# A change to a kernel

A Trainium2 kernel in Tile for eight cores. Each change is traced through the code before it is run; then its result is given, and at the end why.

## The inputs

From the reference program:

~~~python
kernel_name = 'mk_seq_preln_d1_jaxref_r4_49629d'
~~~

The reference program's inputs, by name, type and shape, before any split over the cores:

~~~text
L0_attn_x: bfloat16 [16, 512, 256]
L0_attn_wq: bfloat16 [256, 256]
L0_attn_bq: bfloat16 [256]
L0_attn_wk: bfloat16 [256, 256]
L0_attn_bk: bfloat16 [256]
L0_attn_wv: bfloat16 [256, 256]
L0_attn_bv: bfloat16 [256]
L0_attn_wbeta: bfloat16 [256, 16]
L0_attn_bbeta: bfloat16 [16]
L0_attn_wo: bfloat16 [256, 256]
L0_attn_bo: bfloat16 [256]
L0_attn_w1: bfloat16 [256, 1024]
L0_attn_b1: bfloat16 [1024]
L0_attn_w2: bfloat16 [1024, 256]
L0_attn_b2: bfloat16 [256]
L0_attn_ln1_scale: bfloat16 [256]
L0_attn_ln2_scale: bfloat16 [256]
L0_ffn_weight: bfloat16 [256, 256]
L0_ffn_disha: bfloat16 [64, 256]
~~~

## The kernel

This version passes the check below.

~~~python
import numpy as np
import ml_dtypes
import concourse.bass as bass
import concourse.tile as tile
from concourse import mybir
from concourse.kernels.custom_comms import mesh
BF = mybir.dt.bfloat16
F32 = mybir.dt.float32
I32 = mybir.dt.int32
AF = mybir.ActivationFunctionType
OP = mybir.AluOpType
AX = mybir.AxisListType
P = 128
MAGIC = float(0x5F3759DF)
LAG = 12.0
def input_shard_spec():
    return {"L0_attn_x": (("core_a", "core_b", "hbm"), None, None)}
def _consts():
    p = np.arange(P)
    c = np.zeros((P, 672), np.float32)
    c[:, 0:128] = np.eye(P)
    c[0, 128:256] = 1.0
    t = np.arange(32)
    c[:, 256:288] = (p[:, None] % 32 <= t[None, :]).astype(np.float32)
    c[:, 288:416] = (p[:, None] // 16 == p[None, :] // 16).astype(np.float32)
    tt = np.arange(16)
    c[:, 416:672] = -(tt[None, :] <= tt[:, None]).astype(np.float32).reshape(1, 256)
    f = np.zeros((P, 2), np.float32)
    f[:, 0] = (p % 32 < 16).astype(np.float32)
    f[:, 1] = (p % 32 >= 16).astype(np.float32)
    return c.astype(ml_dtypes.bfloat16), f
def kernel(tc, ins, outs):
    nc = tc.nc
    out = outs[0]
    x = ins["L0_attn_x"]
    g = {k[3:]: v for k, v in ins.items()}
    cb, cf = _consts()
    cb_d = nc.inline_tensor(cb)
    cf_d = nc.inline_tensor(cf)
    U4, H = 4, 16
    UO = (0, 2, 1, 3)
    NS = U4 * H
    from contextlib import ExitStack
    with ExitStack() as es:
        W = es.enter_context(tc.tile_pool(name="w", bufs=1))
        S = es.enter_context(tc.tile_pool(name="s", bufs=2))
        S1 = es.enter_context(tc.tile_pool(name="s1", bufs=1))
        S4 = es.enter_context(tc.tile_pool(name="s4", bufs=4))
        PB = es.enter_context(tc.tile_pool(name="pb", bufs=7, space=bass.MemoryType.PSUM))
        PZ = es.enter_context(tc.tile_pool(name="pz", bufs=1, space=bass.MemoryType.PSUM))
        def bank(dt=F32):
            n = 512 if dt == F32 else 1024
            return PB.tile([P, n], dt, name="bank", tag="bank")
        warm = W.tile([P, 1], F32, name="warm")
        nc.vector.memset(warm[:], 0.0)
        nc.scalar.activation(out=warm[:], in_=warm[:], func=AF.Gelu_apprx_tanh)
        xs = []
        for s in range(2):
            xt = W.tile([P, U4, 256], BF, name=f"x{s}")
            for b in range(2):
                (nc.sync if b == 0 else nc.scalar).dma_start(out=xt[:, 2 * b:2 * b + 2, :], in_=x[b, 256 * s:256 * s + 256].rearrange("(i p) d -> p i d", p=P))
            xs.append(xt)
            if s == 0:
                cst = W.tile([P, 672], BF, name="cst")
                nc.sync.dma_start(out=cst[:], in_=cb_d[:])
                wraw = W.tile([P, 2, 784], BF, name="wraw")
                lnb = W.tile([P, 14], BF, name="lnb")
                nc.scalar.dma_start(out=lnb[:, 0:2], in_=g["attn_ln1_scale"].rearrange("(k p) -> p k", p=P))
                for nm, o, n in (("attn_wq", 0, 256), ("attn_wk", 256, 256), ("attn_wv", 512, 256), ("attn_wbeta", 768, 16)):
                    nc.sync.dma_start(out=wraw[:, :, o:o + n], in_=g[nm].rearrange("(k p) n -> p k n", p=P))
        ident = cst[:, 0:128]
        onesrow = cst[:, 128:256]
        cmask = cst[:, 256:288]
        dmask = cst[:, 288:416]
        tmask = cst[:, 416:672]
        brow = W.tile([P, 528], BF, name="brow")
        brow2 = W.tile([P, 512], BF, name="brow2")
        nc.vector.memset(brow[:].bitcast(F32), 0.0)
        nc.gpsimd.memset(brow2[:], 0.0)
        for nm, o, n in (("attn_bk", 0, 256), ("attn_bv", 256, 256), ("attn_bbeta", 512, 16)):
            nc.scalar.dma_start(out=brow[0:1, o:o + n], in_=g[nm].rearrange("(o n) -> o n", o=1))
        nc.scalar.dma_start(out=lnb[:, 12:14], in_=g["attn_bq"].rearrange("(k p) -> p k", p=P))
        csf = W.tile([P, 2], F32, name="csf")
        nc.scalar.dma_start(out=csf[:], in_=cf_d[:])
        nc.scalar.dma_start(out=lnb[:, 2:4], in_=g["attn_ln2_scale"].rearrange("(k p) -> p k", p=P))
        nc.scalar.dma_start(out=lnb[:, 4:12], in_=g["attn_b1"].rearrange("(m p) -> p m", p=P))
        for nm, o in (("attn_bo", 0), ("attn_b2", 256)):
            nc.scalar.dma_start(out=brow2[0:1, o:o + 256], in_=g[nm].rearrange("(o n) -> o n", o=1))
        wo = W.tile([P, 2, 256], BF, name="wo")
        nc.sync.dma_start(out=wo[:], in_=g["attn_wo"].rearrange("(k p) n -> p k n", p=P))
        w1 = W.tile([P, 2, 1024], BF, name="w1")
        nc.sync.dma_start(out=w1[:], in_=g["attn_w1"].rearrange("(k p) n -> p k n", p=P))
        w2 = W.tile([P, 8, 256], BF, name="w2")
        nc.sync.dma_start(out=w2[:], in_=g["attn_w2"].rearrange("(k p) n -> p k n", p=P))
        wf = W.tile([P, 2, 256], BF, name="wf")
        nc.sync.dma_start(out=wf[:], in_=g["ffn_weight"].rearrange("(k p) n -> p k n", p=P))
        dsh = W.tile([P, 256], BF, name="dsh")
        nc.sync.dma_start(out=dsh[0:64, :], in_=g["ffn_disha"][:, :])
        nc.sync.dma_start(out=dsh[64:128, :], in_=g["ffn_disha"][:, :])
        lnf = W.tile([P, 14], F32, name="lnf")
        nc.vector.tensor_copy(out=lnf[:, 0:2], in_=lnb[:, 0:2])
        wqkv = W.tile([P, 2, 784], BF, name="wqkv")
        perm = lambda t_, o: t_[:, o:o + 16]
        for k in range(2):
            nc.vector.tensor_scalar(out=wqkv[:, k, 0:768], in0=wraw[:, k, 0:768], scalar1=lnf[:, k:k + 1], scalar2=None, op0=OP.mult)
            nc.vector.tensor_scalar(out=wqkv[:, k, 768:784].rearrange("p (j g q) -> p g j q", j=4, g=2), in0=wraw[:, k, 768:784].rearrange("p (g j q) -> p g j q", g=2, j=4), scalar1=lnf[:, k:k + 1], scalar2=None, op0=OP.mult)
        bbs = W.tile([P, 16], BF, name="bbs")
        nc.vector.tensor_copy(out=bbs[:].rearrange("p (j g q) -> p g j q", j=4, g=2), in_=brow[:, 512:528].rearrange("p (g j q) -> p g j q", g=2, j=4))
        nc.vector.tensor_copy(out=lnf[:, 2:14], in_=lnb[:, 2:14])
        Tbd = W.tile([P, NS, 128], BF, name="Tbd")
        Gbd = W.tile([P, NS, 128], BF, name="Gbd")
        Pbs = [W.tile([P, NS, 128], BF, name=f"Pb{s}") for s in range(2)]
        for t_ in (Gbd, Tbd, Pbs[0], Pbs[1]):
            nc.gpsimd.memset(t_[:].rearrange("p n t -> p (n t)").bitcast(F32), 0.0)
        def rsqrt(xin, n, tag, iters=2):
            y = S.tile([P, n], F32, name="rs_y" + tag)
            t = S.tile([P, n], F32, name="rs_t" + tag)
            nc.vector.tensor_scalar(out=y[:].bitcast(I32), in0=xin.bitcast(I32), scalar1=-0.5, scalar2=MAGIC, op0=OP.mult, op1=OP.add)
            for _ in range(iters):
                nc.vector.tensor_tensor(out=t[:], in0=xin, in1=y[:], op=OP.mult)
                nc.vector.scalar_tensor_tensor(out=t[:], in0=t[:], scalar=-0.5, in1=y[:], op0=OP.mult, op1=OP.mult)
                nc.vector.scalar_tensor_tensor(out=y[:], in0=t[:], scalar=1.5, in1=y[:], op0=OP.add, op1=OP.mult)
            return y
        state = {}
        pz = PZ.tile([P, 64], F32, name="pz")
        def front(s):
            mv = S.tile([P, U4, 2], F32, name="mv")
            for u in range(U4):
                st = S4.tile([P, 6], F32, name="st")
                nc.vector.bn_stats(out=st[:], in_=xs[s][:, u, :])
                nc.vector.bn_aggr(out=mv[:, u, :], in_=st[:])
            ve = S.tile([P, 2, U4], F32, name="ve")
            nc.vector.tensor_scalar(out=ve[:, 0, :], in0=mv[:, :, 1], scalar1=1e-5, scalar2=None, op0=OP.add)
            nc.vector.tensor_scalar(out=ve[:, 1, :], in0=mv[:, :, 1], scalar1=1.0 + 1e-6, scalar2=1e-11, op0=OP.mult, op1=OP.add)
            rs2 = rsqrt(ve[:].rearrange("p a u -> p (a u)"), 2 * U4, "a")
            rstd, rc = rs2[:, 0:U4], rs2[:, U4:2 * U4]
            x1 = W.tile([P, U4, 256], BF, name=f"x1_{s}")
            h = S1.tile([P, U4, 256], BF, name="h")
            for u in range(U4):
                nc.vector.tensor_scalar(out=h[:, u, :], in0=xs[s][:, u, :], scalar1=mv[:, u, 0:1], scalar2=rc[:, u:u + 1], op0=OP.subtract, op1=OP.mult)
                nc.gpsimd.tensor_scalar(out=x1[:, u, :], in0=xs[s][:, u, :], scalar1=mv[:, u, 0:1], scalar2=rstd[:, u:u + 1], op0=OP.subtract, op1=OP.mult)
            yield 1.5
            hT = S1.tile([P, 2, 512], BF, name="hT")
            for k in range(2):
                pt = bank(BF)
                for u in range(U4):
                    nc.tensor.transpose(pt[:, u * 128:(u + 1) * 128], h[:, u, k * 128:(k + 1) * 128], ident)
                nc.scalar.copy(out=hT[:, k, :], in_=pt[:, 0:512])
            yield 2
            KV = W.tile([P, U4, 2, 256], BF, name=f"KV{s}")
            ss = S.tile([P, U4, H], F32, name="ss")
            for u in range(U4):
                p1 = bank()
                for k in range(2):
                    nc.tensor.matmul(p1[:], lhsT=hT[:, k, u * 128:(u + 1) * 128], rhs=wqkv[:, k, 256:768], start=(k == 0), stop=False)
                nc.tensor.matmul(p1[:], lhsT=onesrow, rhs=brow[:, 0:512], start=False, stop=True)
                nc.scalar.copy(out=KV[:, u, :, :].rearrange("p a e -> p (a e)"), in_=p1[:])
                ksq = S.tile([P, 256], BF, name="ksq")
                nc.scalar.activation(out=ksq[:], in_=p1[:, 0:256], func=AF.Square)
                nc.vector.tensor_reduce(out=ss[:, u, :], in_=ksq[:].rearrange("p (h e) -> p h e", e=16), axis=AX.X, op=OP.add)
            yield 4
            pbt = bank()
            for u in range(U4):
                sl = slice(u * 16, u * 16 + 16)
                for k in range(2):
                    nc.tensor.matmul(pbt[:, sl], lhsT=hT[:, k, u * 128:(u + 1) * 128], rhs=wqkv[:, k, 768:784], start=(k == 0), stop=False)
                nc.tensor.matmul(pbt[:, sl], lhsT=onesrow, rhs=bbs[:], start=False, stop=True)
            bt = S.tile([P, NS], F32, name="bt")
            nc.scalar.activation(out=bt[:], in_=pbt[:, 0:64], func=AF.Tanh, scale=0.5)
            beta = S.tile([P, NS], BF, name="beta")
            nc.vector.tensor_scalar(out=beta[:], in0=bt[:], scalar1=0.5, scalar2=0.5, op0=OP.mult, op1=OP.add)
            ssf = ss[:].rearrange("p u h -> p (u h)")
            yk = rsqrt(ssf, NS, "k")
            nk = S.tile([P, U4, H], F32, name="nk")
            nkf = nk[:].rearrange("p u h -> p (u h)")
            nc.vector.tensor_tensor(out=nkf, in0=ssf, in1=yk[:], op=OP.mult)
            nc.vector.tensor_scalar(out=nkf, in0=nkf, scalar1=1e-6, scalar2=None, op0=OP.add)
            nc.vector.reciprocal(out=nkf, in_=nkf)
            for u in range(U4):
                kv_ = KV[:, u, 0, :].rearrange("p (h e) -> p h e", e=16)
                nc.vector.tensor_tensor(out=kv_, in0=kv_, in1=nk[:, u, :].unsqueeze(2).broadcast_to([P, H, 16]), op=OP.mult)
            yield 5
            KQT = W.tile([P, 2, 2, 512], BF, name=f"KQT{s}")
            KTm = S1.tile([P, 2, 2, 512], BF, name="KTm")
            for gi in range(2):
                pq = bank()
                for k in range(2):
                    nc.tensor.matmul(pq[:], lhsT=wqkv[:, k, gi * 128:(gi + 1) * 128], rhs=hT[:, k, :], start=(k == 0), stop=(k == 1))
                nc.scalar.activation(out=KQT[:, gi, 1, :], in_=pq[:], func=AF.Identity, bias=lnf[:, 12 + gi:13 + gi])
            pt = bank(BF)
            for gi in range(2):
                for u in range(U4):
                    nc.tensor.transpose(pt[:, gi * 512 + u * 128:gi * 512 + (u + 1) * 128], KV[:, u, 0, gi * 128:(gi + 1) * 128], ident)
            nc.scalar.copy(out=KQT[:, :, 0, :], in_=pt[:].rearrange("p (g n) -> p g n", g=2))
            for q in range(2):
                nc.vector.tensor_scalar(out=KTm[:, q, :, :], in0=KQT[:, :, 0, :], scalar1=csf[:, q:q + 1], scalar2=None, op0=OP.mult)
            yield 3
            Gc = S1.tile([P, NS, 32], BF, name="Gc")
            Pc = S1.tile([P, NS, 32], BF, name="Pc")
            for up in range(2):
                gb = [bank() for _ in range(4)]
                yield 0
                for u2 in range(2):
                    u = up * 2 + u2
                    for gq in range(4):
                        gi, q = gq // 2, gq % 2
                        for r in range(4):
                            tk = slice(u * 128 + 32 * r, u * 128 + 32 * r + 32)
                            for j in range(4):
                                sl = slice(32 * j, 32 * j + 32)
                                nc.tensor.matmul(gb[j][32 * r:32 * r + 32, (u2 * 4 + gq) * 64:(u2 * 4 + gq + 1) * 64].rearrange("p (a t) -> p a t", a=2),
                                                 lhsT=KTm[sl, q, gi, tk], rhs=KQT[sl, gi, :, tk], start=True, stop=True)
                for j in range(4):
                    src = gb[j][:].rearrange("p (u m a t) -> p u m a t", u=2, m=4, a=2)
                    dv = lambda t_: t_.rearrange("p (u j m) t -> p u j m t", u=4, j=4)[:, 2 * up:2 * up + 2, j, :, :]
                    nc.scalar.copy(out=dv(Gc[:]), in_=src[:, :, :, 0, :])
                    nc.vector.tensor_tensor(out=dv(Pc[:]), in0=src[:, :, :, 1, :], in1=cmask.unsqueeze(1).unsqueeze(1).broadcast_to([P, 2, 4, 32]), op=OP.mult)
            for r in range(4):
                nc.sync.dma_start(out=Pbs[s][32 * r:32 * r + 32, :, 32 * r:32 * r + 32], in_=Pc[32 * r:32 * r + 32, :, :])
            yield 6
            bl_p = bank(BF)
            for hf in range(2):
                sl = slice(64 * hf, 64 * hf + 64)
                nc.tensor.transpose(bl_p[sl, 0:64], beta[sl, :], cst[sl, 64 * hf:64 * hf + 64])
            nbl = S.tile([P, 4, 16], BF, name="nbl")
            nc.vector.tensor_scalar(out=nbl[:].rearrange("p u t -> p (u t)"), in0=bl_p[:, 0:64], scalar1=-1.0, scalar2=None, op0=OP.mult)
            BM = S1.tile([P, 16, 4, 16], BF, name="BM")
            for u in range(4):
                nc.gpsimd.tensor_tensor(out=BM[:, :, u, :], in0=tmask.rearrange("p (t j) -> p t j", t=16), in1=nbl[:, u, :].unsqueeze(1).broadcast_to([P, 16, 16]), op=OP.mult)
            AL = S1.tile([P, 16, 16, 4], BF, name="AL")
            for par in range(2):
                gl = bank(BF)
                for t in range(16):
                    for hf in range(2):
                        sl = slice(64 * hf, 64 * hf + 64)
                        nc.tensor.transpose(gl[sl, t * 64:(t + 1) * 64], Gc[sl, :, par * 16 + t], cst[sl, 64 * hf:64 * hf + 64])
                glv = gl[:].rearrange("p (t c q s) -> p c t q s", t=16, c=2, q=2)
                for c2 in range(2):
                    nc.vector.tensor_tensor(out=AL[:, :, :, c2 * 2 + par], in0=glv[:, c2, :, par, :], in1=nbl[:, c2 * 2 + par, :].unsqueeze(2).broadcast_to([P, 16, 16]), op=OP.mult)
            nc.gpsimd.memset(AL[:].rearrange("p t s u -> p (t s) u")[:, 0:256:17, :], 1.0)
            yield 5
            for t in range(1, 15):
                n = 15 - t
                tmp = S.tile([P, 56 * 4], BF, name="tmp")
                tv = tmp[:, 0:n * t * 4].rearrange("p (s j u) -> p s j u", s=n, j=t)
                nc.vector.tensor_tensor(out=tv, in0=AL[:, t + 1:16, t, :].unsqueeze(2).broadcast_to([P, n, t, 4]), in1=AL[:, t, 0:t, :].unsqueeze(1).broadcast_to([P, n, t, 4]), op=OP.mult)
                nc.vector.tensor_tensor(out=AL[:, t + 1:16, 0:t, :], in0=AL[:, t + 1:16, 0:t, :], in1=tv, op=OP.add)
            yield 9
            TL = S1.tile([P, 16, 4, 16], BF, name="TL")
            nc.vector.tensor_tensor(out=TL[:], in0=AL[:].rearrange("p t s u -> p t u s"), in1=BM[:], op=OP.mult)
            tp = bank(BF)
            for t in range(16):
                for hf in range(2):
                    sl = slice(64 * hf, 64 * hf + 64)
                    nc.tensor.transpose(tp[sl, t * 64:(t + 1) * 64], TL[sl, t, :, :].rearrange("p u s -> p (u s)"), cst[sl, 64 * hf:64 * hf + 64])
            Tc = S1.tile([P, NS, 2, 16], BF, name="Tc")
            for q in range(2):
                nc.scalar.activation(out=Tc[:, :, q, :], in_=tp[:].rearrange("p (t n) -> p n t", t=16), func=AF.Copy, scale=csf[:, q:q + 1])
            if s == 1:
                yield "X0"
            for r in range(4):
                nc.sync.dma_start(out=Gbd[32 * r:32 * r + 16, :, 32 * r + 16:32 * r + 32], in_=Gc[32 * r:32 * r + 16, :, 16:32])
            for r, eng in ((2, nc.scalar.copy), (0, nc.vector.tensor_copy), (3, nc.gpsimd.tensor_copy), (1, nc.vector.tensor_copy)):
                eng(out=Tbd[32 * r:32 * r + 32, :, 32 * r:32 * r + 32], in_=Tc[32 * r:32 * r + 32, :, :, :].rearrange("p n q t -> p n (q t)"))
            yield 3
            Xf = S.tile([P, U4, 2, 256], BF, name="Xf")
            hslot = lambda hh: (hh % 8) // 2 * 4 + hh // 8 * 2 + hh % 2
            cv = lambda t_, hh: t_.rearrange("p (a e) -> p a e", a=2)[:, :, hh * 16:(hh + 1) * 16]
            fl = lambda t_: t_.rearrange("p a e -> p (a e)")
            XB = S1.tile([P, 2, U4, 2, 256], BF, name="XB", tag="gt")
            X0, B1 = XB[:, 0], XB[:, 1]
            def apply(M, src, evac):
                for u in UO:
                    pa = bank()
                    for hh in range(H):
                        nc.tensor.matmul(cv(pa[:], hh), lhsT=M[:, u * 16 + hslot(hh), :], rhs=src[:, u, :, hh * 16:(hh + 1) * 16], start=True, stop=True)
                    evac(u, pa)
            apply(Tbd, KV, lambda u, pa: nc.scalar.mul(out=fl(X0[:, u]), in_=pa[:], mul=-1.0))
            yield 2
            apply(Gbd, X0, lambda u, pa: nc.vector.tensor_tensor(out=fl(B1[:, u]), in0=pa[:], in1=fl(KV[:, u]), op=OP.add))
            yield 2
            apply(Tbd, B1, lambda u, pa: nc.scalar.copy(out=fl(Xf[:, u]), in_=pa[:]))
            done.add(f"X{s}")
            yield 3
            WTn = S.tile([P, 2, 512], BF, name="WTn")
            pt = bank(BF)
            for gi in range(2):
                for u in range(U4):
                    nc.tensor.transpose(pt[:, gi * 512 + u * 128:gi * 512 + (u + 1) * 128], Xf[:, u, 0, gi * 128:(gi + 1) * 128], ident)
            nc.scalar.mul(out=WTn[:].rearrange("p g n -> p (g n)"), in_=pt[:], mul=-1.0)
            yield 2
            Fb = S1.tile([P, 8, 4, 128], BF, name="Fb")
            Dc = S1.tile([P, 8, 4, 16], BF, name="Dc")
            for i2 in range(2):
                yield 3 if i2 else 0
                fb = [bank() for _ in range(4)]
                for bg in range(4):
                    b, gi = bg // 2, bg % 2
                    gs = slice(gi * 128, gi * 128 + 128)
                    for r in range(4):
                        qs = slice(32 * r, 32 * r + 32)
                        u = b * 2 + i2
                        nc.tensor.matmul(fb[r][:, bg * 128:(bg + 1) * 128], lhsT=Xf[qs, u, 0, gs], rhs=KV[qs, u, 0, gs], start=True, stop=True)
                for r in range(4):
                    nc.vector.scalar_tensor_tensor(out=Fb[:, i2 * 4 + r, :, :], in0=fb[r][:].rearrange("p (m n) -> p m n", m=4), scalar=-1.0, in1=dmask.unsqueeze(1).broadcast_to([P, 4, 128]), op0=OP.mult, op1=OP.mult)
                db = [bank() for _ in range(4)]
                for bg in range(4):
                    b, gi = bg // 2, bg % 2
                    u = b * 2 + i2
                    for j in range(4):
                        hs = slice(gi * 128 + 32 * j, gi * 128 + 32 * j + 32)
                        for r in range(4):
                            qs = slice(32 * r, 32 * r + 32)
                            nc.tensor.matmul(db[r][32 * j:32 * j + 32, bg * 32:(bg + 1) * 32], lhsT=KV[qs, u, 0, hs], rhs=Xf[qs, u, 1, hs], start=True, stop=True)
                for r in range(4):
                    dt_ = S.tile([P, 4, 16], F32, name="dt")
                    dv = db[r][:, 0:128].rearrange("p (m a e) -> p m a e", m=4, a=2)
                    nc.scalar.activation(out=dt_[:], in_=dv[:, :, 0, :], func=AF.Copy, scale=csf[:, 0:1])
                    nc.vector.scalar_tensor_tensor(out=Dc[:, i2 * 4 + r, :, :], in0=dv[:, :, 1, :], scalar=csf[:, 1:2], in1=dt_[:], op0=OP.mult, op1=OP.add)
            state[s] = dict(x1=x1, KV=KV, KQT=KQT, Xf=Xf, WTn=WTn, Fb=Fb, Dc=Dc)
        Zall = W.tile([P, 17, 64], BF, name="Zall")
        nc.gpsimd.memset(Zall[:, 0, :], 0.0)
        def widen(s, cc):
            Zw = state[s]["Zw"]
            eng = nc.vector if cc % 2 == 0 else nc.gpsimd
            eng.tensor_tensor(out=Zw[:, cc, :, :, :], in0=Zall[:, 8 * s + cc, :].rearrange("p (m e) -> p m e", e=16).unsqueeze(2).broadcast_to([P, 4, 8, 16]),
                              in1=dmask.rearrange("p (h e) -> p h e", e=16).unsqueeze(1).broadcast_to([P, 4, 8, 16]), op=OP.mult)
        def scan(s):
            Fb, Dc = state[s]["Fb"], state[s]["Dc"]
            state[s]["Zw"] = S1.tile([P, 8, 4, 8, 16], BF, name="Zw")
            for cc in range(8):
                c = 8 * s + cc
                if c < 15:
                    nc.tensor.matmul(pz[:], lhsT=ident, rhs=Dc[:, cc, :, :].rearrange("p m e -> p (m e)"), start=(c == 0), stop=True, skip_group_check=True)
                    if c:
                        for bg in range(4):
                            nc.tensor.matmul(pz[:, bg * 16:(bg + 1) * 16], lhsT=Fb[:, cc, bg, :], rhs=Zall[:, c, bg * 16:(bg + 1) * 16], start=False, stop=True, skip_group_check=True)
                    nc.vector.tensor_copy(out=Zall[:, c + 1, :], in_=pz[:])
                if c:
                    widen(s, cc)
                yield 0.7
        def attn_out(s):
            st = state[s]
            Xf, WTn, KQT, x1, Zw = st["Xf"], st["WTn"], st["KQT"], st["x1"], st["Zw"]
            ab = S1.tile([P, U4, 256], BF, name="ab")
            sa = S.tile([P, U4], F32, name="sa")
            st["ab"], st["sa"] = ab, sa
            Uc = S1.tile([P, U4, 256], BF, name="Uc")
            ob = S1.tile([P, U4, 256], BF, name="ob")
            oT = S1.tile([P, 2, U4, 128], BF, name="oT")
            pair = lambda t_: t_.rearrange("p (b e) -> p b e", b=2)
            uv = lambda t_, i2: t_.rearrange("p (b i) e -> p b i e", b=2)[:, :, i2, :]
            for i2 in range(2):
                pu = bank()
                zs = lambda r, b, gi: Zw[:, i2 * 4 + r, b * 2 + gi, :, :].rearrange("p h e -> p (h e)")
                first = lambda r: s == 0 and i2 == 0 and r == 0
                for b in range(2):
                    u, o = b * 2 + i2, b * 256
                    nc.tensor.matmul(pu[:, o:o + 256], lhsT=ident, rhs=Xf[:, u, 1, :], start=(b == 0), stop=True, skip_group_check=True)
                for b in range(2):
                    u, o = b * 2 + i2, b * 256
                    for gi in range(2):
                        for r in range(4):
                            if not first(r):
                                nc.tensor.matmul(pu[32 * r:32 * r + 32, o + gi * 128:o + (gi + 1) * 128], lhsT=WTn[:, gi, u * 128 + 32 * r:u * 128 + 32 * r + 32], rhs=zs(r, b, gi), start=False, stop=True, skip_group_check=True)
                nc.scalar.copy(out=uv(Uc[:], i2), in_=pair(pu[:]))
                yield 1.5
                po = bank()
                z0 = s == 0 and i2 == 0
                def intra(st0):
                    for b in range(2):
                        u, o = b * 2 + i2, b * 256
                        for hh in range(H):
                            nc.tensor.matmul(po[:, o + hh * 16:o + (hh + 1) * 16], lhsT=Pbs[s][:, u * 16 + hslot_(hh), :], rhs=Uc[:, u, hh * 16:(hh + 1) * 16], start=(st0 and b == 0 and hh == 0), stop=True, skip_group_check=True)
                if z0:
                    intra(True)
                for b in range(2):
                    u, o = b * 2 + i2, b * 256
                    for gi in range(2):
                        for r in range(4):
                            if not first(r):
                                nc.tensor.matmul(po[32 * r:32 * r + 32, o + gi * 128:o + (gi + 1) * 128], lhsT=KQT[:, gi, 1, u * 128 + 32 * r:u * 128 + 32 * r + 32], rhs=zs(r, b, gi), start=(not z0 and b == 0 and gi == 0), stop=True, skip_group_check=True)
                if not z0:
                    intra(False)
                nc.vector.tensor_copy(out=uv(ob[:], i2), in_=pair(po[:]))
                yield 1.5
                pt = bank(BF)
                for b in range(2):
                    u = b * 2 + i2
                    for k in range(2):
                        nc.tensor.transpose(pt[:, (k * 2 + b) * 128:(k * 2 + b + 1) * 128], ob[:, u, k * 128:(k + 1) * 128], ident)
                for k in range(2):
                    (nc.scalar.copy if k else nc.vector.tensor_copy)(out=uv(oT[:, k], i2), in_=pair(pt[:, k * 256:(k + 1) * 256]))
                yield 1
                pa = bank()
                for b in range(2):
                    u, o = b * 2 + i2, b * 256
                    for k in range(2):
                        nc.tensor.matmul(pa[:, o:o + 256], lhsT=oT[:, k, u, :], rhs=wo[:, k, :], start=(k == 0), stop=False)
                    nc.tensor.matmul(pa[:, o:o + 256], lhsT=ident, rhs=x1[:, u, :], start=False, stop=False)
                    nc.tensor.matmul(pa[:, o:o + 256], lhsT=onesrow, rhs=brow2[:, 0:256], start=False, stop=True)
                for b in range(2):
                    u, o = b * 2 + i2, b * 256
                    junk = S.tile([P, 256], BF, name="junk")
                    nc.scalar.activation(out=junk[:], in_=pa[:, o:o + 256], func=AF.Square, accum_out=sa[:, u:u + 1])
                nc.vector.tensor_copy(out=uv(ab[:], i2), in_=pair(pa[:]))
                yield 1
        def back(s):
            st = state[s]
            ab, sa = st["ab"], st["sa"]
            ys = W.tile([P, U4, 256], BF, name=f"ys{s}")
            st["ys"] = ys
            nc.vector.tensor_scalar(out=sa[:], in0=sa[:], scalar1=1.0 / 256, scalar2=1e-6, op0=OP.mult, op1=OP.add)
            ra = rsqrt(sa[:], U4, "c")
            h2 = S1.tile([P, U4, 256], BF, name="h2")
            for u in range(U4):
                nc.vector.tensor_scalar(out=h2[:, u, :], in0=ab[:, u, :], scalar1=ra[:, u:u + 1], scalar2=None, op0=OP.mult)
            yield 3
            h2T = S1.tile([P, 2, 512], BF, name="h2T")
            for k in range(2):
                pt = bank(BF)
                for u in range(U4):
                    nc.tensor.transpose(pt[:, u * 128:(u + 1) * 128], h2[:, u, k * 128:(k + 1) * 128], ident)
                nc.scalar.copy(out=h2T[:, k, :], in_=pt[:, 0:512])
            gt = S1.tile([P, 8, 512], BF, name="gt")
            for m in range(8):
                yield 0.8
                pm = bank()
                for k in range(2):
                    nc.tensor.matmul(pm[:], lhsT=w1[:, k, m * 128:(m + 1) * 128], rhs=h2T[:, k, :], start=(k == 0), stop=(k == 1))
                nc.scalar.activation(out=gt[:, m, :], in_=pm[:], func=AF.Gelu_apprx_tanh, bias=lnf[:, 4 + m:5 + m])
            x2 = S1.tile([P, U4, 256], BF, name="x2")
            mv = S.tile([P, U4, 2], F32, name="mv2")
            for u in range(U4):
                yield 1
                pm = bank()
                for m in range(8):
                    nc.tensor.matmul(pm[:, 0:256], lhsT=gt[:, m, u * 128:(u + 1) * 128], rhs=w2[:, m, :], start=(m == 0), stop=False)
                nc.tensor.matmul(pm[:, 0:256], lhsT=ident, rhs=ab[:, u, :], start=False, stop=False)
                nc.tensor.matmul(pm[:, 0:256], lhsT=ident, rhs=xs[s][:, u, :], start=False, stop=False)
                nc.tensor.matmul(pm[:, 0:256], lhsT=onesrow, rhs=brow2[:, 256:512], start=False, stop=True)
                nc.scalar.copy(out=x2[:, u, :], in_=pm[:, 0:256])
                st6 = S4.tile([P, 6], F32, name="st6")
                nc.vector.bn_stats(out=st6[:], in_=pm[:, 0:256])
                nc.vector.bn_aggr(out=mv[:, u, :], in_=st6[:])
            v2 = S.tile([P, U4], F32, name="v2")
            nc.vector.tensor_scalar(out=v2[:], in0=mv[:, :, 1], scalar1=1e-5, scalar2=None, op0=OP.add)
            rs = rsqrt(v2[:], U4, "d")
            h3 = S1.tile([P, U4, 256], BF, name="h3")
            for u in range(U4):
                nc.vector.tensor_scalar(out=h3[:, u, :], in0=x2[:, u, :], scalar1=mv[:, u, 0:1], scalar2=rs[:, u:u + 1], op0=OP.subtract, op1=OP.mult)
            yield 3
            h3T = S1.tile([P, 2, 512], BF, name="h3T")
            for k in range(2):
                pt = bank(BF)
                for u in range(U4):
                    nc.tensor.transpose(pt[:, u * 128:(u + 1) * 128], h3[:, u, k * 128:(k + 1) * 128], ident)
                nc.vector.tensor_copy(out=h3T[:, k, :], in_=pt[:, 0:512])
            for u in range(U4):
                yield 0.8
                pf = bank()
                for k in range(2):
                    nc.tensor.matmul(pf[:, 0:256], lhsT=h3T[:, k, u * 128:(u + 1) * 128], rhs=wts["weff"][:, k, :], start=(k == 0), stop=False)
                nc.tensor.matmul(pf[:, 0:256], lhsT=ident, rhs=x2[:, u, :], start=False, stop=True)
                nc.scalar.copy(out=ys[:, u, :], in_=pf[:, 0:256])
        def gather(s, ys):
            every = (Pbs[0] if s == 0 else Tbd)[:].rearrange("p n t -> p (n t)").rearrange("p (r f) -> p r f", r=8)
            mesh.tile_mesh_allgather_device(tc, every, ys[:].rearrange("p u d -> p (u d)"), "R p f -> S p R f", replica_groups=[list(range(8))], stream=f"g{s}")
            for r in range(8):
                for b in range(2):
                    nc.sync.dma_start(out=out[2 * r + b, 256 * s:256 * s + 256].rearrange("(i p) d -> p i d", p=P), in_=every[:, r, b * 512:b * 512 + 512].rearrange("p (i d) -> p i d", i=2))
        hslot_ = lambda hh: (hh % 8) // 2 * 4 + hh // 8 * 2 + hh % 2
        wts = {}
        done = set()
        def weight_prep():
            for k in range(2):
                nc.vector.tensor_scalar(out=w1[:, k, :], in0=w1[:, k, :], scalar1=lnf[:, 2 + k:3 + k], scalar2=None, op0=OP.mult)
            wts["weff"] = weff = W.tile([P, 2, 256], BF, name="weff")
            pw = bank(BF)
            for ko in range(2):
                for kd in range(2):
                    nc.tensor.transpose(pw[:, kd * 256 + ko * 128:kd * 256 + ko * 128 + 128], wf[:, ko, kd * 128:(kd + 1) * 128], ident)
            nc.vector.tensor_tensor(out=weff[:], in0=pw[:, 0:512].rearrange("p (k n) -> p k n", k=2), in1=dsh[:].unsqueeze(1).broadcast_to([P, 2, 256]), op=OP.add)
        def stream(s):
            yield from front(s)
            if s == 1:
                yield "scan0"
            yield from scan(s)
            done.add(f"scan{s}")
            yield from attn_out(s)
            if s == 0:
                weight_prep()
            yield from back(s)
            gather(s, state[s]["ys"])
        clock = [0.0, LAG]
        live = [stream(0), stream(1)]
        need = [None, None]
        while any(live):
            k = min((k for k in range(2) if live[k] and (need[k] is None or need[k] in done)), key=lambda k: clock[k])
            if need[k] is not None:
                clock[k], need[k] = max(clock), None
            try:
                v = next(live[k])
                if isinstance(v, str):
                    need[k] = v
                else:
                    clock[k] += v
            except StopIteration:
                live[k] = None
~~~

## The check

Each version is built for the chip and then run in the instruction-level simulator with its race detector on. The run must end, and the outputs must be finite and agree with the reference within bounds. A version can fail by a data race, a semaphore race, a deadlock, NaN or inf, wrong values, a read of memory that it has not written, or a refusal by the build. The simulator fills memory that was never written with NaN and refuses most reads of bytes that still belong to an earlier tile. Tile gives a tile its slot at its first write; tiles of one tag take their slots in the order in which the code first writes them, while other ready work may be reordered; a deadlock over slots is found when the kernel is built.

## Change 1, to the kernel above

~~~diff
--- before.py
+++ after.py
@@ -12,7 +12,7 @@
 AX = mybir.AxisListType
 P = 128
 MAGIC = float(0x5F3759DF)
-LAG = 12.0
+LAG = 9.0
 def input_shard_spec():
     return {"L0_attn_x": (("core_a", "core_b", "hbm"), None, None)}
 def _consts():
@@ -139,7 +139,7 @@
             for u in range(U4):
                 nc.vector.tensor_scalar(out=h[:, u, :], in0=xs[s][:, u, :], scalar1=mv[:, u, 0:1], scalar2=rc[:, u:u + 1], op0=OP.subtract, op1=OP.mult)
                 nc.gpsimd.tensor_scalar(out=x1[:, u, :], in0=xs[s][:, u, :], scalar1=mv[:, u, 0:1], scalar2=rstd[:, u:u + 1], op0=OP.subtract, op1=OP.mult)
-            yield 1.5
+            yield 0
             hT = S1.tile([P, 2, 512], BF, name="hT")
             for k in range(2):
                 pt = bank(BF)
@@ -158,7 +158,13 @@
                 ksq = S.tile([P, 256], BF, name="ksq")
                 nc.scalar.activation(out=ksq[:], in_=p1[:, 0:256], func=AF.Square)
                 nc.vector.tensor_reduce(out=ss[:, u, :], in_=ksq[:].rearrange("p (h e) -> p h e", e=16), axis=AX.X, op=OP.add)
-            yield 4
+            yield 6
+            KQT = W.tile([P, 2, 2, 512], BF, name=f"KQT{s}")
+            for gi in range(2):
+                pq = bank()
+                for k in range(2):
+                    nc.tensor.matmul(pq[:], lhsT=wqkv[:, k, gi * 128:(gi + 1) * 128], rhs=hT[:, k, :], start=(k == 0), stop=(k == 1))
+                nc.scalar.activation(out=KQT[:, gi, 1, :], in_=pq[:], func=AF.Identity, bias=lnf[:, 12 + gi:13 + gi])
             pbt = bank()
             for u in range(U4):
                 sl = slice(u * 16, u * 16 + 16)
@@ -179,14 +185,8 @@
             for u in range(U4):
                 kv_ = KV[:, u, 0, :].rearrange("p (h e) -> p h e", e=16)
                 nc.vector.tensor_tensor(out=kv_, in0=kv_, in1=nk[:, u, :].unsqueeze(2).broadcast_to([P, H, 16]), op=OP.mult)
-            yield 5
-            KQT = W.tile([P, 2, 2, 512], BF, name=f"KQT{s}")
+            yield 12
             KTm = S1.tile([P, 2, 2, 512], BF, name="KTm")
-            for gi in range(2):
-                pq = bank()
-                for k in range(2):
-                    nc.tensor.matmul(pq[:], lhsT=wqkv[:, k, gi * 128:(gi + 1) * 128], rhs=hT[:, k, :], start=(k == 0), stop=(k == 1))
-                nc.scalar.activation(out=KQT[:, gi, 1, :], in_=pq[:], func=AF.Identity, bias=lnf[:, 12 + gi:13 + gi])
             pt = bank(BF)
             for gi in range(2):
                 for u in range(U4):
@@ -194,12 +194,12 @@
             nc.scalar.copy(out=KQT[:, :, 0, :], in_=pt[:].rearrange("p (g n) -> p g n", g=2))
             for q in range(2):
                 nc.vector.tensor_scalar(out=KTm[:, q, :, :], in0=KQT[:, :, 0, :], scalar1=csf[:, q:q + 1], scalar2=None, op0=OP.mult)
-            yield 3
+            yield 15
             Gc = S1.tile([P, NS, 32], BF, name="Gc")
             Pc = S1.tile([P, NS, 32], BF, name="Pc")
             for up in range(2):
                 gb = [bank() for _ in range(4)]
-                yield 0
+                yield 15 + 3 * up
                 for u2 in range(2):
                     u = up * 2 + u2
                     for gq in range(4):
@@ -217,7 +217,7 @@
                     nc.vector.tensor_tensor(out=dv(Pc[:]), in0=src[:, :, :, 1, :], in1=cmask.unsqueeze(1).unsqueeze(1).broadcast_to([P, 2, 4, 32]), op=OP.mult)
             for r in range(4):
                 nc.sync.dma_start(out=Pbs[s][32 * r:32 * r + 32, :, 32 * r:32 * r + 32], in_=Pc[32 * r:32 * r + 32, :, :])
-            yield 6
+            yield 22
             bl_p = bank(BF)
             for hf in range(2):
                 sl = slice(64 * hf, 64 * hf + 64)
@@ -238,14 +238,14 @@
                 for c2 in range(2):
                     nc.vector.tensor_tensor(out=AL[:, :, :, c2 * 2 + par], in0=glv[:, c2, :, par, :], in1=nbl[:, c2 * 2 + par, :].unsqueeze(2).broadcast_to([P, 16, 16]), op=OP.mult)
             nc.gpsimd.memset(AL[:].rearrange("p t s u -> p (t s) u")[:, 0:256:17, :], 1.0)
-            yield 5
+            yield 27
             for t in range(1, 15):
                 n = 15 - t
                 tmp = S.tile([P, 56 * 4], BF, name="tmp")
                 tv = tmp[:, 0:n * t * 4].rearrange("p (s j u) -> p s j u", s=n, j=t)
                 nc.vector.tensor_tensor(out=tv, in0=AL[:, t + 1:16, t, :].unsqueeze(2).broadcast_to([P, n, t, 4]), in1=AL[:, t, 0:t, :].unsqueeze(1).broadcast_to([P, n, t, 4]), op=OP.mult)
                 nc.vector.tensor_tensor(out=AL[:, t + 1:16, 0:t, :], in0=AL[:, t + 1:16, 0:t, :], in1=tv, op=OP.add)
-            yield 9
+            yield 37
             TL = S1.tile([P, 16, 4, 16], BF, name="TL")
             nc.vector.tensor_tensor(out=TL[:], in0=AL[:].rearrange("p t s u -> p t u s"), in1=BM[:], op=OP.mult)
             tp = bank(BF)
@@ -262,7 +262,7 @@
                 nc.sync.dma_start(out=Gbd[32 * r:32 * r + 16, :, 32 * r + 16:32 * r + 32], in_=Gc[32 * r:32 * r + 16, :, 16:32])
             for r, eng in ((2, nc.scalar.copy), (0, nc.vector.tensor_copy), (3, nc.gpsimd.tensor_copy), (1, nc.vector.tensor_copy)):
                 eng(out=Tbd[32 * r:32 * r + 32, :, 32 * r:32 * r + 32], in_=Tc[32 * r:32 * r + 32, :, :, :].rearrange("p n q t -> p n (q t)"))
-            yield 3
+            yield 42
             Xf = S.tile([P, U4, 2, 256], BF, name="Xf")
             hslot = lambda hh: (hh % 8) // 2 * 4 + hh // 8 * 2 + hh % 2
             cv = lambda t_, hh: t_.rearrange("p (a e) -> p a e", a=2)[:, :, hh * 16:(hh + 1) * 16]
@@ -276,23 +276,23 @@
                         nc.tensor.matmul(cv(pa[:], hh), lhsT=M[:, u * 16 + hslot(hh), :], rhs=src[:, u, :, hh * 16:(hh + 1) * 16], start=True, stop=True)
                     evac(u, pa)
             apply(Tbd, KV, lambda u, pa: nc.scalar.mul(out=fl(X0[:, u]), in_=pa[:], mul=-1.0))
-            yield 2
+            yield 44
             apply(Gbd, X0, lambda u, pa: nc.vector.tensor_tensor(out=fl(B1[:, u]), in0=pa[:], in1=fl(KV[:, u]), op=OP.add))
-            yield 2
+            yield 46
             apply(Tbd, B1, lambda u, pa: nc.scalar.copy(out=fl(Xf[:, u]), in_=pa[:]))
             done.add(f"X{s}")
-            yield 3
+            yield 49
             WTn = S.tile([P, 2, 512], BF, name="WTn")
             pt = bank(BF)
             for gi in range(2):
                 for u in range(U4):
                     nc.tensor.transpose(pt[:, gi * 512 + u * 128:gi * 512 + (u + 1) * 128], Xf[:, u, 0, gi * 128:(gi + 1) * 128], ident)
             nc.scalar.mul(out=WTn[:].rearrange("p g n -> p (g n)"), in_=pt[:], mul=-1.0)
-            yield 2
+            yield 50
             Fb = S1.tile([P, 8, 4, 128], BF, name="Fb")
             Dc = S1.tile([P, 8, 4, 16], BF, name="Dc")
             for i2 in range(2):
-                yield 3 if i2 else 0
+                yield 50 + 4 * i2
                 fb = [bank() for _ in range(4)]
                 for bg in range(4):
                     b, gi = bg // 2, bg % 2
@@ -338,7 +338,7 @@
                     nc.vector.tensor_copy(out=Zall[:, c + 1, :], in_=pz[:])
                 if c:
                     widen(s, cc)
-                yield 0.7
+                yield 57 + 0.8 * cc
         def attn_out(s):
             st = state[s]
             Xf, WTn, KQT, x1, Zw = st["Xf"], st["WTn"], st["KQT"], st["x1"], st["Zw"]
@@ -364,7 +364,7 @@
                             if not first(r):
                                 nc.tensor.matmul(pu[32 * r:32 * r + 32, o + gi * 128:o + (gi + 1) * 128], lhsT=WTn[:, gi, u * 128 + 32 * r:u * 128 + 32 * r + 32], rhs=zs(r, b, gi), start=False, stop=True, skip_group_check=True)
                 nc.scalar.copy(out=uv(Uc[:], i2), in_=pair(pu[:]))
-                yield 1.5
+                yield 61 + 5 * i2
                 po = bank()
                 z0 = s == 0 and i2 == 0
                 def intra(st0):
@@ -383,7 +383,7 @@
                 if not z0:
                     intra(False)
                 nc.vector.tensor_copy(out=uv(ob[:], i2), in_=pair(po[:]))
-                yield 1.5
+                yield 62.5 + 5 * i2
                 pt = bank(BF)
                 for b in range(2):
                     u = b * 2 + i2
@@ -391,7 +391,7 @@
                         nc.tensor.transpose(pt[:, (k * 2 + b) * 128:(k * 2 + b + 1) * 128], ob[:, u, k * 128:(k + 1) * 128], ident)
                 for k in range(2):
                     (nc.scalar.copy if k else nc.vector.tensor_copy)(out=uv(oT[:, k], i2), in_=pair(pt[:, k * 256:(k + 1) * 256]))
-                yield 1
+                yield 64 + 5 * i2
                 pa = bank()
                 for b in range(2):
                     u, o = b * 2 + i2, b * 256
@@ -404,7 +404,7 @@
                     junk = S.tile([P, 256], BF, name="junk")
                     nc.scalar.activation(out=junk[:], in_=pa[:, o:o + 256], func=AF.Square, accum_out=sa[:, u:u + 1])
                 nc.vector.tensor_copy(out=uv(ab[:], i2), in_=pair(pa[:]))
-                yield 1
+                yield 65 + 5 * i2
         def back(s):
             st = state[s]
             ab, sa = st["ab"], st["sa"]
@@ -415,7 +415,7 @@
             h2 = S1.tile([P, U4, 256], BF, name="h2")
             for u in range(U4):
                 nc.vector.tensor_scalar(out=h2[:, u, :], in0=ab[:, u, :], scalar1=ra[:, u:u + 1], scalar2=None, op0=OP.mult)
-            yield 3
+            yield 72
             h2T = S1.tile([P, 2, 512], BF, name="h2T")
             for k in range(2):
                 pt = bank(BF)
@@ -424,7 +424,7 @@
                 nc.scalar.copy(out=h2T[:, k, :], in_=pt[:, 0:512])
             gt = S1.tile([P, 8, 512], BF, name="gt")
             for m in range(8):
-                yield 0.8
+                yield 73 + 0.8 * m
                 pm = bank()
                 for k in range(2):
                     nc.tensor.matmul(pm[:], lhsT=w1[:, k, m * 128:(m + 1) * 128], rhs=h2T[:, k, :], start=(k == 0), stop=(k == 1))
@@ -432,7 +432,7 @@
             x2 = S1.tile([P, U4, 256], BF, name="x2")
             mv = S.tile([P, U4, 2], F32, name="mv2")
             for u in range(U4):
-                yield 1
+                yield 80 + u
                 pm = bank()
                 for m in range(8):
                     nc.tensor.matmul(pm[:, 0:256], lhsT=gt[:, m, u * 128:(u + 1) * 128], rhs=w2[:, m, :], start=(m == 0), stop=False)
@@ -449,7 +449,7 @@
             h3 = S1.tile([P, U4, 256], BF, name="h3")
             for u in range(U4):
                 nc.vector.tensor_scalar(out=h3[:, u, :], in0=x2[:, u, :], scalar1=mv[:, u, 0:1], scalar2=rs[:, u:u + 1], op0=OP.subtract, op1=OP.mult)
-            yield 3
+            yield 86
             h3T = S1.tile([P, 2, 512], BF, name="h3T")
             for k in range(2):
                 pt = bank(BF)
@@ -457,7 +457,7 @@
                     nc.tensor.transpose(pt[:, u * 128:(u + 1) * 128], h3[:, u, k * 128:(k + 1) * 128], ident)
                 nc.vector.tensor_copy(out=h3T[:, k, :], in_=pt[:, 0:512])
             for u in range(U4):
-                yield 0.8
+                yield 87 + 0.8 * u
                 pf = bank()
                 for k in range(2):
                     nc.tensor.matmul(pf[:, 0:256], lhsT=h3T[:, k, u * 128:(u + 1) * 128], rhs=wts["weff"][:, k, :], start=(k == 0), stop=False)
@@ -492,18 +492,20 @@
                 weight_prep()
             yield from back(s)
             gather(s, state[s]["ys"])
-        clock = [0.0, LAG]
+        off = [0.0, LAG]
+        clock = list(off)
         live = [stream(0), stream(1)]
         need = [None, None]
         while any(live):
             k = min((k for k in range(2) if live[k] and (need[k] is None or need[k] in done)), key=lambda k: clock[k])
             if need[k] is not None:
-                clock[k], need[k] = max(clock), None
+                need[k] = None
+                off[k] += max(0.0, clock[1 - k] - clock[k])
             try:
                 v = next(live[k])
                 if isinstance(v, str):
                     need[k] = v
                 else:
-                    clock[k] += v
+                    clock[k] = off[k] + v
             except StopIteration:
                 live[k] = None
~~~

### Trace

1. Hunks in order.
- `LAG` 12 to 9: the starting clock of stream 1.
- `yield 1.5` becomes `yield 0`, after `h` and `x1`.
- `yield 4` becomes `yield 6`. The `KQT` tile and its `gi` loop (two `pq` banks, reads of `hT`, `wqkv`, `lnf`) move ahead of `pbt`.
- `yield 5` becomes `yield 12`, and the old `KQT` loop is removed. `KTm` stays.
- The remaining `front` yields become 15, 15+3·up, 22, 27, 37, 42, 44, 46, 49, 50, 50+4·i2.
- The yields of `scan`, `attn_out` and `back` become absolute values, 57 to 89.4.
- Driver: new `off`; `clock[k] = off[k] + v`; on release from a need, `off[k]` grows by the positive clock difference.
- No shape, engine operand or semaphore is edited. What changes is the order in which the two streams are traced.

2. Moved block. It reads `hT` (written two segments earlier), `wqkv`, and `lnf[:, 12 + gi:13 + gi]`. That last range is written by `nc.vector.tensor_copy(out=lnf[:, 2:14], in_=lnb[:, 2:14])` before any stream starts. It writes `KQT[:, gi, 1, :]`; half 0 is still written by the `nc.scalar.copy` after the second transposes, before `KTm` reads it. Nothing in the block reads the normalised `KV`. Operands are unchanged: bf16 matmul into an F32 bank, ScalarE reading PSUM. The last `hT` read is now the `pbt` matmul in the same segment.

3. Driver by hand. Ties go to k=0.
- Stream 0 runs at 0, 0, 2, 6, then its clock is 12.
- Stream 1 runs at 9 (`h`), 9 (`hT`), 11 (`KV`), then holds 15.
- Stream 0: 12 (`KTm`), 15, 15 (up=0). Stream 1: 15 (`KQT`, beta). Stream 0: 18 (up=1). Stream 1: 21 (`KTm`). Stream 0: 22 (`AL` fill). Stream 1: 24, 24 (up=0). Stream 0: 27 (recurrence). Stream 1: 27 (up=1), 31 (`AL` fill), 36 (recurrence). Stream 0: 37 (`TL`, `Gbd`, `Tbd`), 42, 44, 46 (`Xf`, `done.add("X0")`).
- Stream 1 at 46 makes `TL` and `Tc`, and yields `"X0"`.

4. Can stream 1 overwrite `Tbd` or `Gbd` before stream 0's three applies? At the tie of 46 stream 0 goes first, and the string need would hold stream 1 anyway. Release occurs at clocks 49 and 46, so `off[1]` becomes 12. Stream 1's writes to `Gbd` and `Tbd` are traced after `apply(Tbd, B1, ...)`, so dependency tracking orders them after those reads.

5. One-slot tiles early on. `h`: stream 1 at 9, stream 0's last read at 0. `hT`: written at 9, last read at 6. `KTm`: 21 against 18. These are already in order.

6. `Gc` crosses. Stream 1's first write is traced at 24, while stream 0's last read is the `Gbd` DMA traced at 37. Could it be a slot cycle? That DMA needs only stream 0's `Gc` and the `Gbd` memset; it needs no bank and nothing of stream 1. Ready work may move ahead, so the slot frees. The passing order also crosses here (27.5 against 35.5), and the dependency argument closes it independently. Up to seven banks may be held by stream 1's `gb` tiles meanwhile; stream 0's `bl_p` and both `gl` banks are first written at 22, ahead of them.

7. `AL` and `BM` cross too: stream 1 fills at 31, stream 0 reads in `TL` at 37. Newly, stream 1's recurrence at 36 also precedes that `TL`. Does `tmp`, with two slots, tie them together? All 14 of stream 0's `tmp` tiles are first written at 27; `TL` uses no `tmp`. `TL` depends on `AL`, `BM` and its own free slot, so VectorE work of stream 1 that is not ready can be passed. Stream 1's `gl` banks are held until `AL` frees, which takes no new bank; the `tp` bank comes only after `TL`. No cycle exists.

8. Middle part.
- Stream 1 writes `Gbd`/`Tbd`, then clock 54. Stream 0: 49, 50, 50, 54 (with cc=0), then 57. Stream 1: 54 (`X0`), 56 (`B1`); stream 0: 57, 57.8; stream 1: 58 (`Xf`), then 61, 62, 62.
- Tag `gt`: `XB` at 42, `XB` at 54, `gt` at 73; stream 1's last `XB` read is at 58. In order.
- `Fb` and `Dc`: stream 0's cc=7 runs at 61.8, stream 1's first write at 62. In order.

9. Backward clock: after cc=7 stream 0 has 62.6, traces `pu` and yields 61. The `done.add(f"scan{s}")` is executed by then. Generator order fixes the work inside one stream, so a smaller clock only lets stream 0 run again: 61, 62.5, 64, 65, then 66. At 66 the tie again favours stream 0, whose second `po` is the last reader of `Zw`. Then stream 1 at 66 finishes `Dc` and yields `"scan0"`. Release: 67.5 − 66 makes `off[1]` 13.5. `scan(1)` starts after all eight `scan(0)` trips, so `pz` accumulates c=0..7 then 8..14, and `Zall[:, 8]` is written first. The `Zw` slot closes with that `po`.

10. Late part. `weight_prep` is traced at 70; stream 1 reaches `back` at 83.5, so scaled `w1` and `wts["weff"]` precede its reads. `Uc`, `ob`, `oT`: stream 0 ends at 69, stream 1 begins at 76.1.

11. `ab` crosses: stream 1's first write is traced at 77.5, stream 0's last read is u=3 at 83. Stream 1's two `pa` tiles can sit in two banks, the second traced at 82.5. The other five serve stream 0's `pm` tiles, which need `gt`, `xs`, `w2` and stream 0's own `ab`. The intervening `pu`, `po`, `pt` drain into `Uc`, `ob`, `oT`, already held by stream 1. Thus `ab` frees.

12. Remaining slots: `gt` of stream 1 at 86.5 follows 83; `h2T` 85.5 follows 78.6; `x2` 93.5 follows 89.4. `gather(0)` takes `Pbs[0]` long after its 66 read, and `gather(1)` takes `Tbd` after stream 1's applies. The unseen mesh helper is untouched. When stream 0 ends no need is outstanding, so `min` has a candidate.

13. PSUM flags and matmul groups are unchanged; `pz` keeps its own bank. The Trainium skill's PSUM page says a start clears bits over the bank, not data, and the moved `pq` groups each own a bank.

14. Weighing. No failure was followed to its end. The riskiest new order is stream 1's recurrence at 36 ahead of stream 0's `TL` at 37, closed because `nc.vector.tensor_tensor(out=TL[:], ...)` depends on stream 0's data alone. The residual risk is a slot deadlock in the scheduler; the forecast is a pass.

Verdict before the run: it passes the check (chance of passing: 83 in 100).

### Result

The version passed the check.

## Why change 1 passed

A near version deadlocked:

~~~text
concourse.bass_interp.DeadlockException: Deadlock detected!
Tile hT_329 (needed by I-335, InstTensorCopy from kernel.py::148) is waiting for a slot of tag 'hT' (without tag= or offset=, a tile's tag is its name) of pool 's1' (bufs=1); all of that tag's slots are held by hT_213.
If the tiles on a line above must be live at the same time, raise bufs= for their tag or give some of them another tag.
Core 0, ins I-345, InstMatmult from kernel.py::155 deadlocked waiting for instruction I-335, InstTensorCopy from kernel.py::148 to complete in instruction I-345
[cut]
~~~

From that version to this one:

~~~diff
--- before.py
+++ after.py
@@ -160,4 +160,10 @@
                 nc.vector.tensor_reduce(out=ss[:, u, :], in_=ksq[:].rearrange("p (h e) -> p h e", e=16), axis=AX.X, op=OP.add)
             yield 6
+            KQT = W.tile([P, 2, 2, 512], BF, name=f"KQT{s}")
+            for gi in range(2):
+                pq = bank()
+                for k in range(2):
+                    nc.tensor.matmul(pq[:], lhsT=wqkv[:, k, gi * 128:(gi + 1) * 128], rhs=hT[:, k, :], start=(k == 0), stop=(k == 1))
+                nc.scalar.activation(out=KQT[:, gi, 1, :], in_=pq[:], func=AF.Identity, bias=lnf[:, 12 + gi:13 + gi])
             pbt = bank()
             for u in range(U4):
@@ -181,11 +187,5 @@
                 nc.vector.tensor_tensor(out=kv_, in0=kv_, in1=nk[:, u, :].unsqueeze(2).broadcast_to([P, H, 16]), op=OP.mult)
             yield 12
-            KQT = W.tile([P, 2, 2, 512], BF, name=f"KQT{s}")
             KTm = S1.tile([P, 2, 2, 512], BF, name="KTm")
-            for gi in range(2):
-                pq = bank()
-                for k in range(2):
-                    nc.tensor.matmul(pq[:], lhsT=wqkv[:, k, gi * 128:(gi + 1) * 128], rhs=hT[:, k, :], start=(k == 0), stop=(k == 1))
-                nc.scalar.activation(out=KQT[:, gi, 1, :], in_=pq[:], func=AF.Identity, bias=lnf[:, 12 + gi:13 + gi])
             pt = bank(BF)
             for gi in range(2):
~~~

The easiest place to break is the single `hT` slot. In the passing version the moved `pq` loop and the `pbt` matmuls read stream 0's `hT` in the segment traced at clock 6, and stream 1's first `hT` write is traced at 9. The old tile's last reader therefore comes first. The line that keeps this right is `rhs=hT[:, k, :]`, now ahead of `pbt = bank()`.

In the near version that loop follows `yield 12`, so stream 0 traces it at 12, after stream 1's `hT` copies (9) and `KV` matmuls (11). The message shows hT_329, needed by I-335, waiting while hT_213 holds the slot, and matmul I-345 waiting for I-335. The rest is cut. The likely closing edge is the `bank` tag: by the check's rule, tiles of one tag are first written in code order, so stream 0's `pq` cannot be first written before stream 1's `p1`. `p1` needs the new `hT`, the new `hT` needs the old one released, and that release needs `pq`.

`Gc`, `AL` and `ab` also cross streams and survive. The `Gbd` DMA and `TL` take no bank. Stream 1's `pa` can be first written without the `ab` slot, which leaves five banks for stream 0's `pm`.

On a chip. No chip run of this version is shown, and a pass in the simulator leaves that open.

The trace in hindsight. Step 5 decided it: "`hT`: written at 9, last read at 6", resting on step 2's finding that the last `hT` read is the `pbt` matmul. The clocks in steps 3, 8 and 9 recount correctly. The pass settles, for the build and simulator, the doubt in step 14 about a slot deadlock over the `Gc`, `AL` and `ab` crossings of steps 6, 7 and 11. Step 12 left the unseen mesh helper alone without guessing.

To carry over. When trace-time interleaving of two streams changes, compare the last read of each one-slot tile with the other stream's first write. Where they cross, check whether that last reader needs a new tile of a shared tag queued behind work that needs the same slot.
